# A change to a kernel

A Trainium2 kernel in raw Bass. Each change is traced through the code before it is run; then its result is given, and at the end why.

## The inputs

The reference program's inputs, by name, type and shape:

~~~text
x: float32 [2, 1024, 256]
ctx_1024: float32 [2, 77, 256]
L0_attn_g1: float32 [256]
L0_attn_Wq: float32 [1024, 256]
L0_attn_Wkv: float32 [128, 256]
L0_attn_Wout: float32 [256, 1024]
L0_attn_g2: float32 [256]
L0_xattn_W_q: float32 [256, 256]
L0_xattn_b_q: float32 [256]
L0_xattn_W_k: float32 [256, 256]
L0_xattn_b_k: float32 [256]
L0_xattn_W_v: float32 [256, 256]
L0_xattn_b_v: float32 [256]
L0_xattn_W_out: float32 [256, 256]
L0_xattn_b_out: float32 [256]
L0_ffn_w_router: float32 [256, 4]
L0_ffn_w_v: float32 [4, 256, 2048]
L0_ffn_w_proj: float32 [4, 1024, 256]
~~~

## The kernel

This version passes the check below. Parts that the changes do not touch are left out, as marked.

~~~python
from contextlib import ExitStack
import concourse.bass as bass
from concourse import mybir
F32 = mybir.dt.float32
F32R = mybir.dt.float32r
I32 = mybir.dt.int32
ACT = mybir.ActivationFunctionType
ALU = mybir.AluOpType
AX = mybir.AxisListType
P = 128
BATCH, SEQ, DIM = 2, 1024, 256
TOKENS = BATCH * SEQ
TILES = TOKENS // P
TPB = SEQ // P
CH = DIM // P
HEADS, DH = 16, 64
GROUPS = 4
HPG = HEADS // GROUPS
QKV = HEADS * DH + 2 * DH
NQ = 3
QB = QKV // NQ
HPB = QB // DH
CTX, CPAD = 77, 80
XH, XD = 16, 16
HK = XH * CPAD
HKC = HK // P
SB = 4 * CPAD
EXP, HID = 4, 1024
SORTED = TOKENS // P + EXP - 1
ROW = DIM + 1
EPS = 1e-5
SIM_SCALE = 16.0
NEG = -1e30
RING = 4
KV = TPB + 2
WB = 3
STAGES = [
    ("xattn_out", 0, -3, 0.00), ("heads_out", 3, -1, 0.02), ("z2_turn", 0, -2, 0.04),
    ("q_turn", 0, 1, 0.06), ("q_turn", 1, 1, 0.09), ("out_turn", 0, -1, 0.12), ("out_turn", 1, -1, 0.14),
    ("x2_logits", 0, -3, 0.15), ("q_turn", 2, 1, 0.17), ("norm_x", 0, 2, 0.19),
    ("q_turn", 3, 1, 0.21), ("q_turn", 4, 1, 0.23),
    ("heads_out", 0, 0, 0.26), ("out_proj", 0, -1, 0.27), ("z_turn", 0, 2, 0.30),
    ("scores", 0, -2, 0.33), ("scores", 1, -2, 0.37), ("xa_norm", 0, -1, 0.39),
    ("scores", 2, -2, 0.41), ("scores", 3, -2, 0.45),
    ("qkv", 0, 2, 0.48), ("x1_stats", 0, -1, 0.50), ("heads_out", 1, 0, 0.51), ("qkv", 1, 2, 0.53),
# ... lines 46 to 50 left out
READER = {
# ... lines 52 to 55 left out
LN = 4
AHEAD = 3
LATER = {"pe": 0, "dve": 2, "act": 3, "pool": 3}
IDLE_POSITIONS = 8
FIRST_SLOT, LAST_SLOT = -2, TILES - 1 + 3
def plan_steps():
    steps, start = [], []
    for t in range(TILES):
        for g in range(GROUPS):
            start.append(len(steps))
            steps += [(t, g, j) for j in range(t % TPB + 1)]
    start.append(len(steps))
    return steps, start
def plan_side(start, freed):
    positions, side = [], []
    counts = {e: sum(1 for q, _ in freed if q == e) for e in ("act", "dve")}
# ... lines 72 to 77 left out
        for name, part, shift, at in sorted(STAGES, key=lambda s: s[3]):
# ... lines 79 to 91 left out
def build(nc, x, wqkv_t, wout_t, g1, g2, ctx_t, xwq, xwk_t, xwv_t, xwout_t, biases, xbout,
          wr_t, w_v, w_proj, out):
    steps, group_start = plan_steps()
    N_STEPS = len(steps)
# ... lines 96 to 105 left out
    group_end = {group_start[n + 1] - 1: n for n in range(len(group_start) - 1)}
    job_of = {(name, part, t): job for here in side for name, part, t, job in here}
    N_SIDE = len(freed)
    x_rows = x.rearrange("(t p) d -> p t d", p=P)
    with ExitStack() as keep:
        def sem(name):
            return keep.enter_context(nc.semaphore(name))
        def sb(ctx, name, shape, dt=F32):
            return ctx.enter_context(nc.sbuf_tensor(name, shape, dt))
        xall = sb(keep, "xall", [P, TILES, ROW])
        ident = sb(keep, "ident", [P, P])
        half = sb(keep, "half", [P, HEADS + 2])
        logits = sb(keep, "logits", [P, TILES, EXP])
        pos_i = sb(keep, "pos_i", [P, TILES], I32)
        expert_i = sb(keep, "expert_i", [P, SORTED + 1], I32)
        tri = sb(keep, "tri", [P, P])
        ones = sb(keep, "ones", [P, P])
        pad_row = sb(keep, "pad_row", [P, ROW])
        idnum = sb(keep, "idnum", [P, TILES], I32)
# ... lines 125 to 131 left out
        G = [sb(early, f"G{b}", [P, CH, HK]) for b in range(BATCH)]
        BI = [sb(early, f"BI{b}", [P, HK], F32R) for b in range(BATCH)]
        VP = [sb(early, f"VP{b}", [P, HKC, DIM]) for b in range(BATCH)]
# ... lines 135 to 186 left out
        mx = sb(early, "mx", [P, XH])
        sc = sb(early, "sc", [P, XH, CPAD])
        sm = sb(early, "sm", [P, XH])
        rsm = sb(early, "rsm", [P, XH])
        pT = sb(early, "pT", [P, HKC, P])
        z3 = sb(early, "z3", [P, DIM])
        junk = sb(early, "junk", [P, DIM])
        early.close()
        late = ExitStack()
        wvs = sb(late, "wvs", [P, EXP, CH, 2 * HID])
        wps = sb(late, "wps", [P, EXP, HID // P, DIM])
        xs = sb(late, "xs", [P, 3, ROW])
        fst = sb(late, "fst", [P, 6])
        fmv = sb(late, "fmv", [P, 2])
        fri = sb(late, "fri", [P, 1])
        frs = sb(late, "frs", [P, 1])
        fz = sb(late, "fz", [P, DIM])
        fzT = sb(late, "fzT", [P, CH, P])
        gate = sb(late, "gate", [P, 2, HID])
        hh = sb(late, "hh", [P, 2, HID])
        hT = sb(late, "hT", [P, HID // P, P])
        res = sb(late, "res", [P, 2, DIM])
        best = sb(late, "best", [P, TILES])
        eq = sb(late, "eq", [P, TILES, EXP])
        oh = sb(late, "oh", [P, TILES, EXP])
        left = sb(late, "left", [P, TILES])
        base = sb(late, "base", [P, TILES + 1, EXP])
        tot = sb(late, "tot", [P, TILES, EXP])
        cnt_i = sb(late, "cnt_i", [P, EXP], I32)
        cnt_s = sb(late, "cnt_s", [P, EXP], I32)
# ... lines 217 to 225 left out
        S = [keep.enter_context(nc.psum_tensor(f"S{n}", [P, 512], F32)) for n in range(AHEAD)]
        O = [keep.enter_context(nc.psum_tensor(f"O{n}", [P, 512], F32)) for n in range(2)]
        W = [keep.enter_context(nc.psum_tensor(f"W{n}", [P, 512], F32)) for n in range(WB)]
        HT = [W[2], S[2]]
        sorted_rows = nc.dram_tensor("sorted_rows", [SORTED * P, ROW], F32, kind="Internal").ap()
# ... lines 231 to 286 left out
        act_done = sem("act_done")
        pe_done = sem("pe_done")
        route = sem("route")
        counted = sem("counted")
        pos_ready = sem("pos_ready")
        pad_out = sem("pad_out")
        scattered = sem("scattered")
        ffn_w = sem("ffn_w")
        tile_num = sem("tile_num")
        xs_in = [sem(f"xs_in{n}") for n in range(3)]
        f_self = sem("f_self")
        f_root = sem("f_root")
        f_step = sem("f_step")
        fz_ready = sem("fz_ready")
        f_turn = sem("f_turn")
        fzT_ready = sem("fzT_ready")
        up_ready = sem("up_ready")
        gate_ready = sem("gate_ready")
        h_ready = sem("h_ready")
        h_turned = sem("h_turned")
        hT_ready = sem("hT_ready")
        down_ready = sem("down_ready")
        res_ready = sem("res_ready")
        stored = [sem(f"stored{n}") for n in range(2)]
        block = keep.enter_context(nc.Block())
        def freed_wait(eng, job):
            if job >= WB:
                who, n = freed[job - WB]
                eng.wait_ge(act_freed if who == "act" else dve_freed, n)
        def store(pool, n):
            pool.wait_ge(res_ready, n + 1)
            pool.indirect_dma_start(out=out, out_offset=bass.IndirectOffsetOnAxis(
                ap=xs[:, n % 3, DIM:ROW].bitcast(I32), axis=0), in_=res[:, n % 2, :], in_offset=None,
                bounds_check=TOKENS - 1, oob_is_err=False).then_inc(stored[n % 2], 16)
        def program(engine):
            for n in range(len(positions) + LATER[engine]):
                k = positions[n] if n < len(positions) else None
                m = n - LATER[engine]
                yield k, side[m] if m >= 0 else []
        def freed_count(name, part, t):
            return freed[job_of[name, part, t]][1]
        def job_count(name, part, t):
            return job_of[name, part, t] + 1
        @block.sync
        def _(sp):
            for b in range(BATCH):
                sp.dma_start(xall[:, b * TPB:(b + 1) * TPB, 0:DIM], x_rows[:, b * TPB:(b + 1) * TPB, :])\
                    .then_inc(x_in[b], 16)
            sp.dma_start(wk[:], xwk_t.rearrange("(c p) n -> p c n", p=P)).then_inc(wk_in, 16)
            sp.dma_start(wv[:], xwv_t.rearrange("(c p) n -> p c n", p=P)).then_inc(wk_in, 16)
            sp.dma_start(ctxs[:], ctx_t.rearrange("(c p) n -> p c n", p=P)).then_inc(wk_in, 16)
            sp.dma_start(bcol[:], biases).then_inc(wk_in, 16)
            sp.dma_start(wq2[:], xwq.rearrange("(c p) n -> p c n", p=P)).then_inc(wk_in, 16)
            sp.dma_start(wo2[:], xwout_t.rearrange("(c p) n -> p c n", p=P)).then_inc(wk_in, 16)
            sp.dma_start(wout[:], wout_t.rearrange("(c p) n -> p c n", p=P)).then_inc(wo_in, 16)
            sp.wait_ge(consts, 14)
            for n in range(SORTED):
                sp.dma_start(sorted_rows[n * P:(n + 1) * P, :], pad_row[:]).then_inc(pad_out, 16)
            sp.wait_ge(logit_ready, TILES)
            sp.wait_ge(act_done, 1)
            sp.wait_ge(pe_done, 1)
            for e in range(EXP):
                sp.dma_start(wvs[:, e], w_v[e].rearrange("(c p) n -> p c n", p=P)).then_inc(ffn_w, 16)
                sp.dma_start(wps[:, e], w_proj[e].rearrange("(c p) n -> p c n", p=P)).then_inc(ffn_w, 16)
            sp.wait_ge(scattered, 16 * TILES)
            for n in range(SORTED):
                if n >= 3:
                    sp.wait_ge(res_ready, n - 2)
                    sp.wait_ge(stored[(n - 3) % 2], 16 * ((n - 3) // 2 + 1))
                sp.dma_start(xs[:, n % 3, :], sorted_rows[n * P:(n + 1) * P, :]).then_inc(xs_in[n % 3], 16)
        @block.gpsimd
        def _(pool):
            nc.gpsimd.memset(ident[:], 0.0).then_inc(consts, 1)
            nc.gpsimd.memset(tri[:], 1.0).then_inc(consts, 1)
            nc.gpsimd.memset(own[:], 1.0).then_inc(consts, 1)
            nc.gpsimd.memset(rowm[:], 0.0).then_inc(consts, 1)
            nc.gpsimd.memset(half[:], -0.5).then_inc(consts, 1)
            nc.gpsimd.memset(ones[:], 1.0).then_inc(consts, 1)
            nc.gpsimd.memset(pad_row[:], 0.0).then_inc(consts, 1)
# ... lines 366 to 394 left out
            n_root = 0
            def root():
                nonlocal n_root
                n_root += 1
                pool.wait_ge(ln_step, n_root)
                if n_root > LN:
                    pool.wait_ge(ln_step, n_root)
                nc.gpsimd.tensor_tensor(rs2[:, n_root % LN, :], ri2[:, n_root % LN, :], half[:, 0:1], ALU.pow).then_inc(ln_root, 1)
            for k, stages in program("pool"):
# ... lines 404 to 408 left out
                for name, part, t, job in stages:
# ... lines 410 to 425 left out
                    elif name == "xa_norm":
                        pool.wait_ge(xa_ready, t + 1)
                        nc.gpsimd.tensor_tensor(xa[:], xa[:], g2b[:], ALU.mult).then_inc(xa_step, 1)
                        pool.wait_ge(xa_step, t + 1)
                        nc.gpsimd.tensor_tensor(xall[:, t, 0:DIM], xall[:, t, 0:DIM], xa[:], ALU.add)\
# ... lines 431 to 437 left out
                    elif name == "probs_norm":
                        pool.wait_ge(rsm_ready, t + 1)
                        nc.gpsimd.tensor_tensor(sc[:], sc[:], rsm[:].unsqueeze(2).broadcast_to([P, XH, CPAD]),
                                                ALU.mult).then_inc(pn_ready, 1)
                    elif name == "xattn_out":
                        root()
            pool.wait_ge(pad_out, 16 * SORTED)
            pool.wait_ge(x2_ready, TILES)
            pool.wait_ge(logit_ready, TILES)
            nc.gpsimd.iota(tnum_i[:], pattern=[[1, SORTED + 1]], base=0, channel_multiplier=0).then_inc(tile_num, 1)
            pool.wait_ge(pos_ready, 1)
            for t in range(TILES):
                pool.indirect_dma_start(out=sorted_rows, out_offset=bass.IndirectOffsetOnAxis(ap=pos_i[:, t:t + 1], axis=0),
                                        in_=xall[:, t, :], in_offset=None).then_inc(scattered, 16)
            for n in range(SORTED):
                pool.wait_ge(f_step, n + 1)
                nc.gpsimd.tensor_tensor(frs[:], fri[:], half[:, 0:1], ALU.pow).then_inc(f_root, 1)
                if n >= 1:
                    store(pool, n - 1)
            store(pool, SORTED - 1)
            for n in range(2):
                pool.wait_ge(stored[n], 16 * ((SORTED - n + 1) // 2))
        @block.scalar
        def _(act):
            carried = set()
            def carry_off(G_):
                if G_ in carried or (G_ == len(group_start) - 2 and False):
                    return
                carried.add(G_)
                act.wait_ge(pv_done, group_start[G_ + 1])
                if G_ >= 2:
                    act.wait_ge(rl_ready, G_ - 1)
                nc.scalar.copy(oT[0:DH + 1, G_ % 2, :], O[G_ % 2][0:DH + 1, :]).then_inc(ot_ready, 1)
            act.dma_start(wqkv[:], wqkv_t.rearrange("(c p) n -> p c n", p=P)).then_inc(w_in, 16)
            act.dma_start(g1c[:], g1).then_inc(w_in, 16)
            for job, s in enumerate(setup):
# ... lines 474 to 477 left out
                if s[0] == "g":
                    _, b, c, n = s
                    nc.scalar.copy(G[b][:, c, n * SB:(n + 1) * SB], w[:, 0:SB]).then_inc(act_freed, 1)
                elif s[0] == "bias":
                    _, b, n = s
                    if b > 0 and n == 0:
                        act.wait_ge(bias_step, 5 * b)
                    nc.scalar.copy(braw[:, n * SB:(n + 1) * SB], w[:, 0:SB]).then_inc(act_freed, 1)
                else:
                    _, b, n = s
                    nc.scalar.copy(VP[b][:, n, :], w[:, 0:DIM]).then_inc(act_freed, 1)
            seen_last = False
            for k, stages in program("act"):
# ... lines 491 to 499 left out
                for name, part, t, job in stages:
                    if name == "z_turn":
                        act.wait_ge(side_ready, job + 1)
                        if t >= 1:
                            act.wait_ge(side_ready, job_count("qkv", 2, t - 1))
                        nc.scalar.copy(zT[:].rearrange("p c n -> p (c n)"), W[job % WB][:, 0:DIM]).then_inc(act_freed, 1)
                    elif name == "qkv":
                        act.wait_ge(side_ready, job + 1)
                        if t >= 1 and part == 0:
                            act.wait_ge(qn_ready, t)
                            act.wait_ge(sq_ready, t)
                        nc.scalar.copy(qraw[:, part * QB:(part + 1) * QB], W[job % WB][:, 0:QB]).then_inc(act_freed, 1)
                    elif name == "qkv_squares":
                        act.wait_ge(act_freed, freed_count("qkv", 2, t))
# ... lines 514 to 516 left out
                    elif name == "q_high":
                        act.wait_ge(qn_ready, t + 1)
                        if t >= 1:
                            act.wait_ge(side_ready, job_count("q_turn", 4, t - 1))
                            act.wait_ge(v_ready, 2 * t)
                            act.wait_ge(kdup_ready, 2 * t)
                        nc.scalar.copy(qhl[:, :, 0, :], qn[:]).then_inc(qhi_ready, 1)
                    elif name == "q_turn" and part in (0, 2):
                        act.wait_ge(side_ready, job + 1)
# ... lines 526 to 541 left out
                    elif name == "z2_turn":
                        act.wait_ge(side_ready, job + 1)
                        if t >= 1:
                            act.wait_ge(side_ready, job_count("scores", 3, t - 1))
                        nc.scalar.copy(z2T[:].rearrange("p c n -> p (c n)"), W[job % WB][:, 0:DIM]).then_inc(act_freed, 1)
                    elif name == "probs_exp":
                        act.wait_ge(sc_ready, t + 1)
# ... lines 549 to 555 left out
                                       W[job % WB][:, 0:c * P]).then_inc(act_freed, 1)
                if k is None and seen_last:
                    for e in sorted(group_end):
                        if e > N_STEPS - 1 - AHEAD and group_end[e] not in carried:
                            carry_off(group_end[e])
            act.wait_ge(act_freed, max(n for e, n in freed if e == "act"))
            act.wait_ge(pe_ready, TILES)
            act.wait_ge(qhi_ready, TILES)
            act.sem_inc(act_done, 1)
            for n in range(SORTED + 1):
                if n < SORTED:
                    act.wait_ge(f_turn, n + 1)
                    if n >= 1:
                        act.wait_ge(up_ready, 2 * n)
                    nc.scalar.copy(fzT[:].rearrange("p c n -> p (c n)"), W[0][:, 0:DIM]).then_inc(fzT_ready, 1)
                if n >= 1:
                    for c in range(2):
                        act.wait_ge(h_turned, 2 * (n - 1) + c + 1)
                        if n >= 2 and c == 0:
                            act.wait_ge(down_ready, n - 1)
                        nc.scalar.copy(hT[:, 4 * c:4 * c + 4, :].rearrange("p c q -> p (c q)"), HT[c][:])\
                            .then_inc(hT_ready, 1)
                if n < SORTED:
                    for c in range(2):
                        act.wait_ge(up_ready, 2 * n + 1)
                        if n >= 2:
                            act.wait_ge(h_ready, 2 * (n - 1))
                        nc.scalar.activation(gate[:, n % 2, c * 512:(c + 1) * 512], S[c][:], ACT.Silu)\
                            .then_inc(gate_ready, 1)
        @block.vector
        def _(dve):
            n_ln = 0
            n_used = 0
            n_self = 0
            def own_step(ins):
                nonlocal n_self
                n_self += 1
                ins.then_inc(ln_self, 1)
                dve.wait_ge(ln_self, n_self)
            def root_of(src):
                nonlocal n_ln
                n_ln += 1
                n = n_ln % LN
                own_step(nc.vector.bn_stats(st2[:], src))
                own_step(nc.vector.bn_aggr(mv2[:, n, :], st2[:]))
                if n_ln > LN:
                    dve.wait_ge(ln_root, n_ln - LN)
                nc.vector.tensor_scalar(ri2[:, n, :], mv2[:, n, 1:2], EPS, None, ALU.add).then_inc(ln_step, 1)
            def normed(out_, src):
                nonlocal n_used
                n_used += 1
                dve.wait_ge(ln_root, n_used)
                return nc.vector.tensor_scalar(out_, src, mv2[:, n_used % LN, 0:1], rs2[:, n_used % LN, :],
                                               ALU.subtract, ALU.mult)
# ... lines 610 to 615 left out
            for t in range(TILES):
                dve.wait_ge(x_in[t // TPB], 16)
                nc.vector.bn_stats(stat[:, t, :], xall[:, t, 0:DIM]).then_inc(stats_ok, 1)
            for t in range(TILES):
                dve.wait_ge(stats_ok, t + 1)
                nc.vector.bn_aggr(mv[:, t, :], stat[:, t, :]).then_inc(stats_ok, 1)
            dve.wait_ge(stats_ok, 2 * TILES)
            nc.vector.tensor_scalar(rin[:], mv[:, :, 1], 1.0 + EPS, EPS * EPS, ALU.mult, ALU.add).then_inc(stats_in, 1)
            dve.wait_ge(w_in, 32)
            for c in range(CH):
                nc.vector.tensor_scalar(wqkv[:, c, :], wqkv[:, c, :], g1c[:, c:c + 1], None, ALU.mult).then_inc(wq_scaled, 1)
            dve.wait_ge(wk_in, 16 * 6)
            for m in range(CH):
                nc.vector.tensor_copy(bqb[:, m, :], bcol[:, 0, m:m + 1].broadcast_to([P, P])).then_inc(bd_ready, 1)
            for m in range(4):
                dve.wait_ge(side_ready, m + 1)
                src = W[m % WB][:, 0:BATCH * CTX].rearrange("p (b k) -> p b k", b=BATCH)
                nc.vector.tensor_scalar(kvT[:, m, :, 0:CTX], src, bcol[:, 1 + m // CH, m % CH:m % CH + 1],
                                        0.25 if m < CH else 1.0, ALU.add, ALU.mult).then_inc(dve_freed, 1)
            dve.wait_ge(dve_freed, 4)
            dve.wait_ge(own_ok, 2)
            dve.wait_ge(consts, 14)
            for b in range(BATCH):
                if b > 0:
                    dve.wait_ge(side_ready, 4 + 22 * b)
                for m in range(CH):
                    for dst, src in ((kbd, m), (vbd, CH + m)):
                        nc.vector.tensor_tensor(dst[:, m], own[:], kvT[:, src, b, :].unsqueeze(1).broadcast_to([P, 8, CPAD]),
                                                ALU.mult).then_inc(bd_ready, 1)
                dve.wait_ge(act_freed, 22 * b + 12)
                pads = braw[:].rearrange("p (h k) -> p h k", k=CPAD)[:, :, CTX:CPAD]
# ... lines 647 to 649 left out
                dve.wait_ge(bias_step, 5 * b + 2)
                nc.vector.tensor_tensor(blo[:], braw[:], bhi[:].bitcast(F32), ALU.subtract).then_inc(bias_step, 1)
                dve.wait_ge(bias_step, 5 * b + 3)
                nc.vector.tensor_scalar(blo[:], blo[:], rowm[:, 1:2], None, ALU.mult).then_inc(bias_step, 1)
                dve.wait_ge(bias_step, 5 * b + 4)
                nc.vector.scalar_tensor_tensor(out=BI[b][:], in0=bhi[:].bitcast(F32), scalar=rowm[:, 0:1], in1=blo[:],
                                               op0=ALU.mult, op1=ALU.add).then_inc(bias_step, 1)
            nc.vector.tensor_scalar(pick[:], ones[:], rowm[:, 0:1], rowm[:, 1:2], ALU.mult, ALU.add).then_inc(bias_step, 1)
            dve.wait_ge(bias_step, 5 * BATCH + 1)
            dve.wait_ge(side_ready, len(setup))
            dve.wait_ge(act_freed, len(setup) - 4)
            nc.vector.memset(vhi[:, :, DH:DH + 2].bitcast(F32), 1.0).then_inc(dconst, 1)
            nc.vector.memset(vlo[:, :, DH:DH + 2].bitcast(F32), 0.0).then_inc(dconst, 1)
            dve.wait_ge(rstd_ok, 1)
            diag = 0
            for k, stages in program("dve"):
                if k is not None:
# ... lines 667 to 676 left out
                    nc.vector.tensor_tensor(pl[:, k % RING, :], pr[:, k % RING, :], ph[:, k % RING, :].bitcast(F32),
                                            ALU.subtract).then_inc(pl_ready, 1)
                for name, part, t, job in stages:
                    if name == "norm_x":
# ... lines 681 to 748 left out
                    elif name == "scores":
# ... lines 750 to 752 left out
                        src = W[job % WB][:, 0:SB].rearrange("p (h k) -> p h k", k=CPAD)
                        nc.vector.tensor_reduce(mx[:, 4 * part:4 * part + 4], src, AX.X, ALU.max).then_inc(mx_ready, 1)
                        dve.wait_ge(mx_ready, 4 * t + part + 1)
                        nc.vector.tensor_tensor(sc[:, 4 * part:4 * part + 4, :], src,
                                                mx[:, 4 * part:4 * part + 4].unsqueeze(2).broadcast_to([P, 4, CPAD]),
                                                ALU.subtract).then_inc(dve_freed, 1)
                        if part == 3:
                            dve.wait_ge(dve_freed, freed[job][1])
                            dve.sem_inc(sc_ready, 1)
                    elif name == "probs_sum":
                        dve.wait_ge(pe_ready, t + 1)
                        nc.vector.tensor_reduce(sm[:], sc[:], AX.X, ALU.add).then_inc(sm_ready, 1)
                        dve.wait_ge(sm_ready, t + 1)
                        if t >= 1:
# ... lines 767 to 784 left out
            n_r = 0
            def r(ins):
                nonlocal n_r
                n_r += 1
                ins.then_inc(route, 1)
                dve.wait_ge(route, n_r)
# ... lines 791 to 799 left out
            N_OH = n_r
# ... lines 801 to 823 left out
                                                 op0=ALU.is_ge, op1=ALU.add))
            r(nc.vector.tensor_copy(expert_i[:], ecmp[:]))
            assert n_r == ROUTE_STEPS
            n_f = 0
            def f(ins):
                nonlocal n_f
                n_f += 1
                ins.then_inc(f_self, 1)
                dve.wait_ge(f_self, n_f)
            for n in range(SORTED + 1):
                if n < SORTED:
                    src = xs[:, n % 3, 0:DIM]
                    dve.wait_ge(xs_in[n % 3], 16 * (n // 3 + 1))
                    f(nc.vector.bn_stats(fst[:], src))
                    f(nc.vector.bn_aggr(fmv[:], fst[:]))
                    nc.vector.tensor_scalar(fri[:], fmv[:, 1:2], EPS, None, ALU.add).then_inc(f_step, 1)
                    dve.wait_ge(f_root, n + 1)
                    if n >= 1:
                        dve.wait_ge(f_turn, n)
                    nc.vector.tensor_scalar(fz[:], src, fmv[:, 0:1], frs[:], ALU.subtract, ALU.mult).then_inc(fz_ready, 1)
                if n >= 1:
                    dve.wait_ge(down_ready, n)
                    if n >= 3:
                        dve.wait_ge(stored[(n - 1) % 2], 16 * ((n - 1) // 2))
                    nc.vector.tensor_tensor(res[:, (n - 1) % 2, :], xs[:, (n - 1) % 3, 0:DIM], W[1][:, 0:DIM], ALU.add)\
                        .then_inc(res_ready, 1)
                if n < SORTED:
                    for c in range(2):
                        dve.wait_ge(gate_ready, 2 * n + c + 1)
                        dve.wait_ge(up_ready, 2 * n + 2)
                        if n >= 2:
                            dve.wait_ge(h_turned, 2 * (n - 1))
                        nc.vector.tensor_tensor(hh[:, n % 2, c * 512:(c + 1) * 512], gate[:, n % 2, c * 512:(c + 1) * 512],
                                                O[c][:], ALU.mult).then_inc(h_ready, 1)
        @block.tensor
        def _(pe):
            pe.wait_ge(wk_in, 16 * 6)
            pe.wait_ge(consts, 14)
            for job, s in enumerate(setup):
                freed_wait(pe, job)
                w = W[job % WB]
                if s[0] == "kv":
                    m = s[1]
# ... lines 867 to 890 left out
            pe.wait_ge(bias_step, 5 * BATCH + 1)
            def scores_of(k):
                t, g, j = steps[k]
                if k >= AHEAD:
                    pe.wait_ge(p_ready, k - AHEAD + 1)
                if g == 0 and j == 0:
                    pe.wait_ge(act_freed, freed_count("q_turn", 4, t))
                    pe.wait_ge(dve_freed, freed_count("q_turn", 3, t))
                ks = (t - t % TPB + j) % KV
                q = qT[t % 2][:, HPG * g:HPG * (g + 1), :].rearrange("p h q -> p (h q)")
                nc.tensor.matmul(S[k % AHEAD][:], kT[:, ks, 0, :], q, start=True, stop=False)
                nc.tensor.matmul(S[k % AHEAD][:], kT[:, ks, 1, :], q, start=False, stop=True).then_inc(s_ready, 1)
            def values_of(k):
                t, g, j = steps[k]
                G_ = GROUPS * t + g
# ... lines 906 to 916 left out
                pe.wait_ge(pl_ready, k + 1)
                nc.tensor.matmul(o, vhi[:, vs, 0:DH + 1], pl[:, k % RING, :], start=False, stop=last).then_inc(pv_done, 1)
            for k, stages in program("pe"):
                if k == 0:
# ... lines 921 to 999 left out
                            mm = nc.tensor.matmul(W[job % WB][:, 0:DIM], pT[:, c, :], VP[b][:, c, :], start=c == 0, stop=c == HKC - 1)
                        mm.then_inc(side_ready, 1)
            pe.wait_ge(side_ready, N_SIDE)
            pe.sem_inc(pe_done, 1)
            pe.wait_ge(route, ONEHOT_STEPS)
            oh2 = oh[:].rearrange("p t e -> p (t e)")
            nc.tensor.matmul(W[0][:, 0:TILES * EXP], tri[:], oh2, start=True, stop=True)
            nc.tensor.matmul(W[1][:, 0:TILES * EXP], ones[:], oh2, start=True, stop=True).then_inc(counted, 1)
            pe.wait_ge(route, ROUTE_STEPS)
            pe.wait_ge(ffn_w, 16 * 2 * EXP)
            def turn_rows(n):
                pe.wait_ge(fz_ready, n + 1)
                if n >= 1:
                    pe.wait_ge(fzT_ready, n)
                for c in range(CH):
                    mm = nc.tensor.transpose(W[0][:, c * P:(c + 1) * P], fz[:, c * P:(c + 1) * P], ident[:])
                mm.then_inc(f_turn, 1)
            def up(n):
                expert = pe.value_load(expert_i[0:1, n:n + 1], min_val=0, max_val=EXP - 1)
                pe.wait_ge(fzT_ready, n + 1)
                flat = wvs[:].rearrange("p e c n -> p (e c n)")
                for half_, banks in ((0, S[0:2]), (1, O)):
                    for q in range(2):
                        if n >= 1:
                            pe.wait_ge(gate_ready if half_ == 0 else h_ready, 2 * (n - 1) + q + 1)
                        for c in range(CH):
                            at = expert * (CH * 2 * HID) + (c * 2 * HID + half_ * HID + q * 512)
                            mm = nc.tensor.matmul(banks[q][:], fzT[:, c, :], flat[:, bass.ds(at, 512)],
                                                  start=c == 0, stop=c == CH - 1)
                    mm.then_inc(up_ready, 1)
                return expert
            def down(n, expert):
                for q in range(2):
                    pe.wait_ge(h_ready, 2 * n + 2)
                    if n >= 1:
                        pe.wait_ge(hT_ready, 2 * (n - 1) + q + 1)
                    for c in range(4):
                        mm = nc.tensor.transpose(HT[q][:, c * P:(c + 1) * P],
                                                 hh[:, n % 2, (4 * q + c) * P:(4 * q + c + 1) * P], ident[:])
                    mm.then_inc(h_turned, 1)
                if n >= 1:
                    pe.wait_ge(res_ready, n)
                flat = wps[:].rearrange("p e c n -> p (e c n)")
                for c in range(HID // P):
                    pe.wait_ge(hT_ready, 2 * n + c // 4 + 1)
                    at = expert * (HID // P * DIM) + c * DIM
                    mm = nc.tensor.matmul(W[1][:, 0:DIM], hT[:, c, :], flat[:, bass.ds(at, DIM)],
                                          start=c == 0, stop=c == HID // P - 1)
                mm.then_inc(down_ready, 1)
            before = None
            for n in range(SORTED + 1):
                if n < SORTED:
                    turn_rows(n)
                if n >= 1:
                    down(n - 1, before)
                if n < SORTED:
                    before = up(n)
ONEHOT_STEPS = 10
ROUTE_STEPS = 46
def kernel(**inputs):
    import numpy as np
    import concourse.bacc as bacc
    from concourse.bass_utils import run_bass_kernel_spmd
    i = {k: np.asarray(v) for k, v in inputs.items()}
    wqkv = np.concatenate([i["L0_attn_Wq"], i["L0_attn_Wkv"]], axis=0)
    arrays = {
        "x": i["x"].reshape(TOKENS, DIM),
        "wqkv_t": wqkv.T,
        "wout_t": i["L0_attn_Wout"].T,
        "g1": i["L0_attn_g1"].reshape(CH, P).T,
        "g2": i["L0_attn_g2"],
        "ctx_t": i["ctx_1024"].transpose(2, 0, 1).reshape(DIM, BATCH * CTX),
        "xwq": i["L0_xattn_W_q"],
        "xwk_t": i["L0_xattn_W_k"].T,
        "xwv_t": i["L0_xattn_W_v"].T,
        "xwout_t": i["L0_xattn_W_out"].T,
        "biases": np.stack([i[f"L0_xattn_b_{w}"].reshape(CH, P).T for w in "qkv"], axis=1),
        "xbout": i["L0_xattn_b_out"],
        "wr_t": i["L0_ffn_w_router"].T,
        "w_v": i["L0_ffn_w_v"],
        "w_proj": i["L0_ffn_w_proj"],
    }
    nc = bacc.Bacc("TRN2", target_bir_lowering=False, num_devices=1)
    args, feed = {}, {}
    for name, a in arrays.items():
        a = np.ascontiguousarray(a)
        feed[f"in_{name}"] = a
        args[name] = nc.dram_tensor(f"in_{name}", a.shape, mybir.dt.from_np(a.dtype), kind="ExternalInput").ap()
    out = nc.dram_tensor("out_0", (TOKENS, DIM), F32, kind="ExternalOutput").ap()
    build(nc, out=out, **args)
    r = run_bass_kernel_spmd(nc, [feed], core_ids=[0])
    return r.results[0]["out_0"].reshape(BATCH, SEQ, DIM)
~~~

## The check

Each version is built for the chip and then run in the instruction-level simulator with its race detector on. The run must end, and the outputs must be finite and agree with the reference within bounds. A version can fail by a data race, a semaphore race, a deadlock, NaN or inf, wrong values, a read of memory that it has not written, or a refusal by the build. The simulator fills memory that was never written with NaN and refuses most reads of bytes that still belong to an earlier tile.

## Change 1, to the kernel above

~~~diff
--- before.py
+++ after.py
@@ -33,6 +33,7 @@
 NEG = -1e30
 RING = 4
 KV = TPB + 2
+XS = 4
 WB = 3
 STAGES = [
     ("xattn_out", 0, -3, 0.00), ("heads_out", 3, -1, 0.02), ("z2_turn", 0, -2, 0.04),
@@ -112,6 +113,13 @@
             return keep.enter_context(nc.semaphore(name))
         def sb(ctx, name, shape, dt=F32):
             return ctx.enter_context(nc.sbuf_tensor(name, shape, dt))
+        under = ExitStack()
+        fz = sb(under, "fz", [P, DIM])
+        fzh = sb(under, "fzh", [P, CH, P], F32R)
+        fzl = sb(under, "fzl", [P, CH, P], F32R)
+        gate = sb(under, "gate", [P, 2, HID])
+        hT = sb(under, "hT", [P, HID // P, P])
+        under.close()
         xall = sb(keep, "xall", [P, TILES, ROW])
         ident = sb(keep, "ident", [P, P])
         half = sb(keep, "half", [P, HEADS + 2])
@@ -193,18 +201,15 @@
         junk = sb(early, "junk", [P, DIM])
         early.close()
         late = ExitStack()
-        wvs = sb(late, "wvs", [P, EXP, CH, 2 * HID])
+        raw = sb(late, "raw", [P, 2, 2 * HID])
+        whi = sb(late, "whi", [P, EXP, CH, 2 * HID], F32R)
+        wlo = sb(late, "wlo", [P, EXP, CH, 2 * HID], F32R)
         wps = sb(late, "wps", [P, EXP, HID // P, DIM])
-        xs = sb(late, "xs", [P, 3, ROW])
+        xs = sb(late, "xs", [P, XS, ROW])
         fst = sb(late, "fst", [P, 6])
         fmv = sb(late, "fmv", [P, 2])
         fri = sb(late, "fri", [P, 1])
         frs = sb(late, "frs", [P, 1])
-        fz = sb(late, "fz", [P, DIM])
-        fzT = sb(late, "fzT", [P, CH, P])
-        gate = sb(late, "gate", [P, 2, HID])
-        hh = sb(late, "hh", [P, 2, HID])
-        hT = sb(late, "hT", [P, HID // P, P])
         res = sb(late, "res", [P, 2, DIM])
         best = sb(late, "best", [P, TILES])
         eq = sb(late, "eq", [P, TILES, EXP])
@@ -293,7 +298,11 @@
         scattered = sem("scattered")
         ffn_w = sem("ffn_w")
         tile_num = sem("tile_num")
-        xs_in = [sem(f"xs_in{n}") for n in range(3)]
+        xs_in = [sem(f"xs_in{n}") for n in range(XS)]
+        raw_in = [sem(f"raw_in{n}") for n in range(2)]
+        whi_ready = sem("whi_ready")
+        wlo_ready = sem("wlo_ready")
+        fzh_ready = sem("fzh_ready")
         f_self = sem("f_self")
         f_root = sem("f_root")
         f_step = sem("f_step")
@@ -316,7 +325,7 @@
         def store(pool, n):
             pool.wait_ge(res_ready, n + 1)
             pool.indirect_dma_start(out=out, out_offset=bass.IndirectOffsetOnAxis(
-                ap=xs[:, n % 3, DIM:ROW].bitcast(I32), axis=0), in_=res[:, n % 2, :], in_offset=None,
+                ap=xs[:, n % XS, DIM:ROW].bitcast(I32), axis=0), in_=res[:, n % 2, :], in_offset=None,
                 bounds_check=TOKENS - 1, oob_is_err=False).then_inc(stored[n % 2], 16)
         def program(engine):
             for n in range(len(positions) + LATER[engine]):
@@ -345,15 +354,18 @@
             sp.wait_ge(logit_ready, TILES)
             sp.wait_ge(act_done, 1)
             sp.wait_ge(pe_done, 1)
-            for e in range(EXP):
-                sp.dma_start(wvs[:, e], w_v[e].rearrange("(c p) n -> p c n", p=P)).then_inc(ffn_w, 16)
-                sp.dma_start(wps[:, e], w_proj[e].rearrange("(c p) n -> p c n", p=P)).then_inc(ffn_w, 16)
+            for n in range(EXP * CH):
+                e, c = n // CH, n % CH
+                if n >= 2:
+                    sp.wait_ge(wlo_ready, n - 1)
+                sp.dma_start(raw[:, n % 2, :], w_v[e, c * P:(c + 1) * P, :]).then_inc(raw_in[n % 2], 16)
+                if c == 0:
+                    sp.dma_start(wps[:, e], w_proj[e].rearrange("(c p) n -> p c n", p=P)).then_inc(ffn_w, 16)
             sp.wait_ge(scattered, 16 * TILES)
             for n in range(SORTED):
-                if n >= 3:
-                    sp.wait_ge(res_ready, n - 2)
-                    sp.wait_ge(stored[(n - 3) % 2], 16 * ((n - 3) // 2 + 1))
-                sp.dma_start(xs[:, n % 3, :], sorted_rows[n * P:(n + 1) * P, :]).then_inc(xs_in[n % 3], 16)
+                if n >= XS:
+                    sp.wait_ge(stored[(n - XS) % 2], 16 * ((n - XS) // 2 + 1))
+                sp.dma_start(xs[:, n % XS, :], sorted_rows[n * P:(n + 1) * P, :]).then_inc(xs_in[n % XS], 16)
         @block.gpsimd
         def _(pool):
             nc.gpsimd.memset(ident[:], 0.0).then_inc(consts, 1)
@@ -452,8 +464,9 @@
             for n in range(SORTED):
                 pool.wait_ge(f_step, n + 1)
                 nc.gpsimd.tensor_tensor(frs[:], fri[:], half[:, 0:1], ALU.pow).then_inc(f_root, 1)
-                if n >= 1:
-                    store(pool, n - 1)
+                if n >= 2:
+                    store(pool, n - 2)
+            store(pool, SORTED - 2)
             store(pool, SORTED - 1)
             for n in range(2):
                 pool.wait_ge(stored[n], 16 * ((SORTED - n + 1) // 2))
@@ -562,26 +575,32 @@
             act.wait_ge(pe_ready, TILES)
             act.wait_ge(qhi_ready, TILES)
             act.sem_inc(act_done, 1)
-            for n in range(SORTED + 1):
-                if n < SORTED:
-                    act.wait_ge(f_turn, n + 1)
-                    if n >= 1:
-                        act.wait_ge(up_ready, 2 * n)
-                    nc.scalar.copy(fzT[:].rearrange("p c n -> p (c n)"), W[0][:, 0:DIM]).then_inc(fzT_ready, 1)
+            for n in range(EXP * CH):
+                act.wait_ge(raw_in[n % 2], 16 * (n // 2 + 1))
+                nc.scalar.copy(whi[:, n // CH, n % CH, :], raw[:, n % 2, :]).then_inc(whi_ready, 1)
+            def rows_high(n):
+                act.wait_ge(f_turn, n + 1)
                 if n >= 1:
-                    for c in range(2):
-                        act.wait_ge(h_turned, 2 * (n - 1) + c + 1)
-                        if n >= 2 and c == 0:
-                            act.wait_ge(down_ready, n - 1)
-                        nc.scalar.copy(hT[:, 4 * c:4 * c + 4, :].rearrange("p c q -> p (c q)"), HT[c][:])\
-                            .then_inc(hT_ready, 1)
-                if n < SORTED:
-                    for c in range(2):
-                        act.wait_ge(up_ready, 2 * n + 1)
-                        if n >= 2:
-                            act.wait_ge(h_ready, 2 * (n - 1))
-                        nc.scalar.activation(gate[:, n % 2, c * 512:(c + 1) * 512], S[c][:], ACT.Silu)\
-                            .then_inc(gate_ready, 1)
+                    act.wait_ge(up_ready, 2 * n)
+                nc.scalar.copy(fzh[:].rearrange("p c n -> p (c n)"), W[0][:, 0:DIM]).then_inc(fzh_ready, 1)
+            def hidden_out(n):
+                for c in range(2):
+                    act.wait_ge(h_turned, 2 * n + c + 1)
+                    if n >= 1 and c == 0:
+                        act.wait_ge(down_ready, n)
+                    nc.scalar.copy(hT[:, 4 * c:4 * c + 4, :].rearrange("p c q -> p (c q)"), HT[c][:]).then_inc(hT_ready, 1)
+            rows_high(0)
+            for n in range(SORTED):
+                act.wait_ge(up_ready, 2 * n + 1)
+                if n >= 2:
+                    act.wait_ge(h_turned, 2 * (n - 1))
+                for c in range(2):
+                    nc.scalar.activation(gate[:, n % 2, c * 512:(c + 1) * 512], S[c][:], ACT.Silu).then_inc(gate_ready, 1)
+                if n + 1 < SORTED:
+                    rows_high(n + 1)
+                if n >= 1:
+                    hidden_out(n - 1)
+            hidden_out(SORTED - 1)
         @block.vector
         def _(dve):
             n_ln = 0
@@ -830,31 +849,46 @@
                 n_f += 1
                 ins.then_inc(f_self, 1)
                 dve.wait_ge(f_self, n_f)
-            for n in range(SORTED + 1):
-                if n < SORTED:
-                    src = xs[:, n % 3, 0:DIM]
-                    dve.wait_ge(xs_in[n % 3], 16 * (n // 3 + 1))
-                    f(nc.vector.bn_stats(fst[:], src))
-                    f(nc.vector.bn_aggr(fmv[:], fst[:]))
-                    nc.vector.tensor_scalar(fri[:], fmv[:, 1:2], EPS, None, ALU.add).then_inc(f_step, 1)
-                    dve.wait_ge(f_root, n + 1)
-                    if n >= 1:
-                        dve.wait_ge(f_turn, n)
-                    nc.vector.tensor_scalar(fz[:], src, fmv[:, 0:1], frs[:], ALU.subtract, ALU.mult).then_inc(fz_ready, 1)
+            for n in range(EXP * CH):
+                dve.wait_ge(whi_ready, n + 1)
+                nc.vector.tensor_tensor(wlo[:, n // CH, n % CH, :], raw[:, n % 2, :],
+                                        whi[:, n // CH, n % CH, :].bitcast(F32), ALU.subtract).then_inc(wlo_ready, 1)
+            def norm_rows(n):
+                src = xs[:, n % XS, 0:DIM]
+                dve.wait_ge(xs_in[n % XS], 16 * (n // XS + 1))
+                f(nc.vector.bn_stats(fst[:], src))
+                f(nc.vector.bn_aggr(fmv[:], fst[:]))
+                nc.vector.tensor_scalar(fri[:], fmv[:, 1:2], EPS, None, ALU.add).then_inc(f_step, 1)
+                dve.wait_ge(f_root, n + 1)
                 if n >= 1:
-                    dve.wait_ge(down_ready, n)
-                    if n >= 3:
-                        dve.wait_ge(stored[(n - 1) % 2], 16 * ((n - 1) // 2))
-                    nc.vector.tensor_tensor(res[:, (n - 1) % 2, :], xs[:, (n - 1) % 3, 0:DIM], W[1][:, 0:DIM], ALU.add)\
-                        .then_inc(res_ready, 1)
-                if n < SORTED:
-                    for c in range(2):
-                        dve.wait_ge(gate_ready, 2 * n + c + 1)
-                        dve.wait_ge(up_ready, 2 * n + 2)
-                        if n >= 2:
-                            dve.wait_ge(h_turned, 2 * (n - 1))
-                        nc.vector.tensor_tensor(hh[:, n % 2, c * 512:(c + 1) * 512], gate[:, n % 2, c * 512:(c + 1) * 512],
-                                                O[c][:], ALU.mult).then_inc(h_ready, 1)
+                    dve.wait_ge(f_turn, n)
+                nc.vector.tensor_scalar(fz[:], src, fmv[:, 0:1], frs[:], ALU.subtract, ALU.mult).then_inc(fz_ready, 1)
+            def rows_low(n):
+                dve.wait_ge(fzh_ready, n + 1)
+                nc.vector.tensor_tensor(fzl[:].rearrange("p c n -> p (c n)"), W[0][:, 0:DIM],
+                                        fzh[:].rearrange("p c n -> p (c n)").bitcast(F32), ALU.subtract)\
+                    .then_inc(fzT_ready, 1)
+            def add_rows(n):
+                dve.wait_ge(down_ready, n + 1)
+                if n >= 2:
+                    dve.wait_ge(stored[n % 2], 16 * (n // 2))
+                nc.vector.tensor_tensor(res[:, n % 2, :], xs[:, n % XS, 0:DIM], W[1][:, 0:DIM], ALU.add)\
+                    .then_inc(res_ready, 1)
+            norm_rows(0)
+            rows_low(0)
+            for n in range(SORTED):
+                if n + 1 < SORTED:
+                    norm_rows(n + 1)
+                for c in range(2):
+                    dve.wait_ge(gate_ready, 2 * n + c + 1)
+                    dve.wait_ge(up_ready, 2 * n + 2)
+                    nc.vector.tensor_tensor(gate[:, n % 2, c * 512:(c + 1) * 512], gate[:, n % 2, c * 512:(c + 1) * 512],
+                                            O[c][:], ALU.mult).then_inc(h_ready, 1)
+                if n + 1 < SORTED:
+                    rows_low(n + 1)
+                if n >= 1:
+                    add_rows(n - 1)
+            add_rows(SORTED - 1)
         @block.tensor
         def _(pe):
             pe.wait_ge(wk_in, 16 * 6)
@@ -1006,7 +1040,8 @@
             nc.tensor.matmul(W[0][:, 0:TILES * EXP], tri[:], oh2, start=True, stop=True)
             nc.tensor.matmul(W[1][:, 0:TILES * EXP], ones[:], oh2, start=True, stop=True).then_inc(counted, 1)
             pe.wait_ge(route, ROUTE_STEPS)
-            pe.wait_ge(ffn_w, 16 * 2 * EXP)
+            pe.wait_ge(ffn_w, 16 * EXP)
+            pe.wait_ge(wlo_ready, EXP * CH)
             def turn_rows(n):
                 pe.wait_ge(fz_ready, n + 1)
                 if n >= 1:
@@ -1017,43 +1052,50 @@
             def up(n):
                 expert = pe.value_load(expert_i[0:1, n:n + 1], min_val=0, max_val=EXP - 1)
                 pe.wait_ge(fzT_ready, n + 1)
-                flat = wvs[:].rearrange("p e c n -> p (e c n)")
-                for half_, banks in ((0, S[0:2]), (1, O)):
+                hi, lo = (w[:].rearrange("p e c n -> p (e c n)") for w in (whi, wlo))
+                passes = [(rows, w, c) for c in range(CH) for rows, w in ((fzh, hi), (fzl, hi), (fzh, lo))]
+                for part, banks in ((0, S[0:2]), (1, O)):
                     for q in range(2):
                         if n >= 1:
-                            pe.wait_ge(gate_ready if half_ == 0 else h_ready, 2 * (n - 1) + q + 1)
-                        for c in range(CH):
-                            at = expert * (CH * 2 * HID) + (c * 2 * HID + half_ * HID + q * 512)
-                            mm = nc.tensor.matmul(banks[q][:], fzT[:, c, :], flat[:, bass.ds(at, 512)],
-                                                  start=c == 0, stop=c == CH - 1)
+                            pe.wait_ge(gate_ready if part == 0 else h_ready, 2 * (n - 1) + q + 1)
+                        for m, (rows, w, c) in enumerate(passes):
+                            at = expert * (CH * 2 * HID) + (c * 2 * HID + part * HID + q * 512)
+                            mm = nc.tensor.matmul(banks[q][:], rows[:, c, :], w[:, bass.ds(at, 512)],
+                                                  start=m == 0, stop=m == len(passes) - 1)
                     mm.then_inc(up_ready, 1)
                 return expert
-            def down(n, expert):
+            def turn_hidden(n):
+                pe.wait_ge(h_ready, 2 * n + 2)
                 for q in range(2):
-                    pe.wait_ge(h_ready, 2 * n + 2)
                     if n >= 1:
                         pe.wait_ge(hT_ready, 2 * (n - 1) + q + 1)
                     for c in range(4):
                         mm = nc.tensor.transpose(HT[q][:, c * P:(c + 1) * P],
-                                                 hh[:, n % 2, (4 * q + c) * P:(4 * q + c + 1) * P], ident[:])
+                                                 gate[:, n % 2, (4 * q + c) * P:(4 * q + c + 1) * P], ident[:])
                     mm.then_inc(h_turned, 1)
+            def down(n, expert):
                 if n >= 1:
                     pe.wait_ge(res_ready, n)
                 flat = wps[:].rearrange("p e c n -> p (e c n)")
                 for c in range(HID // P):
-                    pe.wait_ge(hT_ready, 2 * n + c // 4 + 1)
+                    if c % 4 == 0:
+                        pe.wait_ge(hT_ready, 2 * n + c // 4 + 1)
                     at = expert * (HID // P * DIM) + c * DIM
                     mm = nc.tensor.matmul(W[1][:, 0:DIM], hT[:, c, :], flat[:, bass.ds(at, DIM)],
                                           start=c == 0, stop=c == HID // P - 1)
                 mm.then_inc(down_ready, 1)
+            turn_rows(0)
             before = None
-            for n in range(SORTED + 1):
-                if n < SORTED:
-                    turn_rows(n)
+            for n in range(SORTED):
+                expert = up(n)
+                if n + 1 < SORTED:
+                    turn_rows(n + 1)
                 if n >= 1:
+                    turn_hidden(n - 1)
                     down(n - 1, before)
-                if n < SORTED:
-                    before = up(n)
+                before = expert
+            turn_hidden(SORTED - 1)
+            down(SORTED - 1, before)
 ONEHOT_STEPS = 10
 ROUTE_STEPS = 46
 def kernel(**inputs):
~~~

### Trace

1. The hunks in order:
- Constant `XS = 4` is added.
- `under` allocates fz, fzh, fzl, gate and hT, then closes before `xall`.
- Late space: wvs goes; raw, whi and wlo come; xs has 4 slots; fz, fzT, gate, hh and hT go.
- Semaphores: xs_in x4, raw_in x2, whi_ready, wlo_ready, fzh_ready.
- `store` indexes by XS.
- SP: 8 raw loads, 4 wps loads, xs ring of 4.
- Pool: stores run two tiles behind.
- ACT: whi copies, rows_high, silu, hidden_out.
- DVE: wlo subtraction, norm_rows, rows_low, in-place gate product, add_rows.
- PE: ffn_w 64 plus wlo_ready 8; six matmuls per bank; new order of turn_rows, turn_hidden and down.

2. Is the overlay on xall large enough, and is xall dead? fz 1024, fzh 1024, fzl 1024, gate 8192 and hT 4096 make 15360 bytes. xall holds 16*257*4 = 16448, so only xall is overlaid. The last printed reader of xall is the scatter. SP does `wait_ge(scattered, 16 * TILES)` before any xs load, and DVE writes fz after `xs_in[0]` and `f_root`. fzh follows f_turn, fzl follows fzh_ready, gate follows up_ready, hT follows h_turned. All descend from xs_in[0], hence from all 16 scatters. Closed.

3. Space. Late: raw 16384, whi 65536, wlo 65536, wps 32768, xs 4112, fst to frs 40, res 2048, sum 186424. best 64, eq 256, oh 256, left 64, base 272, tot 256, cnt_i and cnt_s 32 give 187624. Keep: xall 16448, ident 512, half 72, logits 256, pos_i 64, expert_i 80, tri 512, ones 512, pad_row 1028, idnum 64, sum 19548. Total 207172. The Trainium skill's SBUF page gives 224 KiB less 16 KiB of scratch, about 208 KiB; about 5,700 bytes remain for the left-out late declarations (lines 217 to 225). The printed names that must be declared in lines 217 to 225, tnum_i (80) and ecmp (about 80), are small. The sum cannot be completed, so a residue stays.

4. Do whi and wlo overwrite live early buffers? The first raw load follows logit_ready 16, act_done and pe_done. whi follows raw_in, wlo follows whi_ready. logit_ready 16 comes after the last tile's stages. ACT and PE drain before their done increments. The small DVE buffers (best, eq, oh) move to higher offsets; the waits before routing are left out, so nothing is claimed there.

5. Weight ring. Load n=2 waits wlo_ready 1, so wlo 0 has read raw[0], and that DVE instruction had waited for whi_ready 1. Load 7 waits 6, which covers wlo 5 in slot 1. ACT at n=7 waits raw_in[1] >= 64, four loads. Load n waits for the subtraction of n-2, which itself follows load n-2, so each raw_in has one transfer in flight. ffn_w totals 4*16 = 64, the full count, and `wait_ge(ffn_w, 16 * EXP)` is 64. wlo_ready reaches 8. Closed.

6. Could the weight ring deadlock with routing? DVE finishes routing before wlo 0. PE issues `counted` before its ffn_w wait. Pool's printed waits before scattering (pad_out, x2_ready, logit_ready, pos_ready) do not need SP's raw loop. SP waits for scatters after the weights, and Pool's scatters do not need SP by then. No cycle.

7. Operands. whi and fzh are written by ACT copies with F32R output; wlo and fzl by DVE subtractions with F32R output. Both matmul operands are F32R in all three products, and subtractions read the high part through bitcast(F32). rows_low has one PSUM input. `at` peaks at 3*4096 + 2048 + 1024 + 512 = 15872, and 512 more ends at 16384, the whole flat size. The six products start with m == 0 and stop at m == 5, and each bank holds one group. The loop variable `part` shadows nothing needed. Legal.

8. W[0], fzh and fzl. turn_rows(1) waits fzT_ready 1: DVE has read W[0], after fzh_ready 1, so ACT has too, and the two readers are ordered on the bank. rows_high(1) waits up_ready 2, so up(0) has read both fzh and fzl. rows_low(1) waits fzh_ready 2 and inherits that. For n=9: f_turn 10 and up_ready 18. up(18) waits fzT_ready 19. Closed.

9. gate in place. Silu(2) waits h_turned 2, which is turn_hidden(0) having read slot 0. DVE multiplies c after gate_ready 2n+c+1 and up_ready 2n+2. turn_hidden(n) waits h_ready 2n+2. Silu(18) waits h_turned 34, tiles 0 to 16. Banks: up(n) waits gate_ready 2(n-1)+q+1 for S[q] and h_ready of the same value for O[q]. Closed by these lines.

10. HT, hT and W[1]. turn_hidden(1) waits hT_ready 1, then 2. hidden_out(1) waits down_ready 1 before overwriting hT. down(n) waits hT_ready 2n+1 at c=0 and 2n+2 at c=4; the c between are covered. down(1) waits res_ready 1, so W[1] was read. Closed.

11. DVE scratch. norm_rows(1) rewrites fst and fmv after fz(0). rows_low(0) in between waits fzh_ready 1, which needs f_turn 1, which needs fz_ready 1, so the earlier read of fmv and frs is complete. For a middle tile, rows_low(n+1) does the same before norm_rows(n+2). fri is covered by f_root; fz by f_turn n. Closed.

12. xs and res rings. SP at n=4 waits stored[0] >= 16, store(0), which followed res_ready 1. At n=18 it waits stored[0] >= 128, stores 0 to 14. add_rows(2) waits stored[0] >= 16; add_rows(17) waits stored[1] >= 128, eight stores; add_rows(18) waits stored[0] >= 144, nine stores, 0 to 16. Each same-parity store follows its predecessor through that wait, so no mixed count. xs_in[n%4] also has one transfer in flight. Pool's final waits are 160 and 144, matching 10 and 9 stores.

13. Deadlock in the tile loop? Pool at n does pow(n), then waits res_ready n-1. DVE iteration n-1 runs norm_rows(n), products, rows_low(n), add_rows(n-2), giving that value. PE iteration n: up(n) needs rows_low(n) from DVE n-1; turn_rows(n+1) needs norm_rows(n+1), whose f_turn n+1 is turn_rows(n). down(n-1) needs ACT iteration n: up_ready 2n+2 and f_turn n+2, both earlier on PE. ACT's turn_hidden needs, n-2 and n-1, are also earlier. SP's load n+1 needs store(n-3), issued by Pool at n-1. The tail stores 17 and 18 follow the loop's 16. No cycle.

14. No fault found. The riskiest new access is the overlay of fz, gate and hT on xall, closed by the scattered wait ahead of xs_in[0]. The remaining doubts are the uncompleted space total and early buffers in left-out lines. The forecast is a pass.

Verdict before the run: it passes the check (chance of passing: 83 in 100).

### Result

The version passed the check.

## Why change 1 passed

A near version deadlocked:

~~~text
DeadlockException: Deadlock detected!
simulate(): machine quiescent with 5 timeline(s) still parked — deadlock:
  Core 0: DVE waits for PL, PL waits for DVE.
  Core 0: DVE is stuck at I-6387 (EventSemaphore, just before kernel.py:864): f_root (Sem176) is 2 and must be >= 3. PL I-748 (TensorTensor, kernel.py:466) would add 1, but comes 2 instructions after I-745, where PL is stuck; 16 more instructions would add to it.
  Core 0: PL is stuck at I-745 (RegisterMove, just before kernel.py:327): res_ready (Sem187) is 0 and must be >= 1. DVE I-6398 (TensorTensor, kernel.py:874) would add 1, but comes 7 instructions after I-6387, where DVE is stuck; 18 more instructions would add to it.
[cut]
~~~

From that version to this one:

~~~diff
--- before.py
+++ after.py
@@ -465,6 +465,7 @@
                 pool.wait_ge(f_step, n + 1)
                 nc.gpsimd.tensor_tensor(frs[:], fri[:], half[:, 0:1], ALU.pow).then_inc(f_root, 1)
-                if n >= 1:
-                    store(pool, n - 1)
+                if n >= 2:
+                    store(pool, n - 2)
+            store(pool, SORTED - 2)
             store(pool, SORTED - 1)
             for n in range(2):
~~~

The change could most easily have broken in the order of `norm_rows`, `add_rows` and the stores. DVE's trip n runs `norm_rows(n + 1)` before `add_rows(n - 1)`. `norm_rows(2)` waits for `f_root` 3, and the first `res_ready` increment, from `add_rows(0)`, stands behind it in trip 1.

With `store(pool, n - 1)`, the near version's Pool at n = 1 raises `f_root` to 2. It then waits in `store(pool, 0)` for `res_ready` 1, ahead of the pow of n = 2. The message shows exactly this: `f_root` is 2 and must be >= 3, while `res_ready` is 0 and must be >= 1, each increment behind the other engine's wait.

With `if n >= 2:` and `store(pool, n - 2)`, Pool issues the pow of n = 2 before its first store. DVE passes `norm_rows(2)` and reaches `add_rows(0)`. In general Pool at n waits for `res_ready` n - 1, which `add_rows(n - 2)` gives in DVE's trip n - 1, after a `norm_rows(n)` whose root Pool has already issued. The two stores after the loop cover tiles 17 and 18.

The rule comes from the code and the message: an engine's in-order stream must not wait for a result that lies behind something it has yet to issue.

The trace in hindsight. The forecast was right. Step 13 decided it: it pairs Pool's wait for `res_ready` n-1 with `add_rows(n-2)` in DVE's trip n-1, the point on which the near version hung. Step 14 ranks the xall overlay as riskiest, while the near run shows how little slack the store lag has.

Step 4 rested on left-out stages for "logit_ready 16 comes after the last tile's stages" and left the routing buffers open. Step 6 relied on left-out routing lines. Step 3 could not complete its total. The pass settles that the build found space and that the simulator reported no race on the early buffers. A chip run is not run.

To carry over. When a loop is pipelined so that one engine requests tile n+1's helper result before it finishes tile n-1, check the helper engine's stream at the first trips: no wait for a finished tile may stand ahead of the helper result that the finishing engine needs first.
